# A change to a kernel

A Trainium2 kernel in raw Bass. Each change is traced through the code before it is run; then its result is given, and at the end why.

## The inputs

The reference program's inputs, by name, type and shape:

~~~text
dense_ctx: float32 [512, 16]
ids: int32 [512, 39]
tbl_0: float32 [1000, 16]
tbl_1: float32 [1000, 16]
tbl_2: float32 [1250, 16]
tbl_3: float32 [1000, 16]
tbl_4: float32 [1000, 16]
tbl_5: float32 [125000, 16]
tbl_6: float32 [125000, 16]
tbl_7: float32 [1000, 16]
tbl_8: float32 [1000, 16]
tbl_9: float32 [125000, 16]
tbl_10: float32 [12500, 16]
tbl_11: float32 [125000, 16]
tbl_12: float32 [1250, 16]
tbl_13: float32 [1000, 16]
tbl_14: float32 [12500, 16]
tbl_15: float32 [1000, 16]
tbl_16: float32 [1250, 16]
tbl_17: float32 [125000, 16]
tbl_18: float32 [12500, 16]
tbl_19: float32 [125000, 16]
tbl_20: float32 [1000, 16]
tbl_21: float32 [1000, 16]
tbl_22: float32 [1000, 16]
tbl_23: float32 [1000, 16]
tbl_24: float32 [1000, 16]
tbl_25: float32 [1000, 16]
tbl_26: float32 [1000, 16]
tbl_27: float32 [125000, 16]
tbl_28: float32 [1000, 16]
tbl_29: float32 [12500, 16]
tbl_30: float32 [1250, 16]
tbl_31: float32 [1000, 16]
tbl_32: float32 [125000, 16]
tbl_33: float32 [1000, 16]
tbl_34: float32 [1250, 16]
tbl_35: float32 [125000, 16]
tbl_36: float32 [12500, 16]
tbl_37: float32 [1250, 16]
tbl_38: float32 [1250, 16]
W_top1: float32 [208, 512]
b_top1: float32 [512]
W_top2: float32 [512, 256]
b_top2: float32 [256]
W_top3: float32 [256, 1]
L0_rec_W0: float32 [1521, 128]
L0_rec_W1: float32 [2496, 128]
~~~

## The kernel

This version passes the check below.

~~~python
from contextlib import ExitStack
import numpy as np
import concourse.bass as bass
from concourse import mybir
ALU = mybir.AluOpType
ACT = mybir.ActivationFunctionType
F32 = mybir.dt.float32
I32 = mybir.dt.int32
AX_X = mybir.AxisListType.X
P = 128
F = 39
D = 16
B = 512
NF1 = 64
L = 128
NC = 512
SIZES = [18] + [32] * 15 + [14]
CH = len(SIZES)
FIRST = [sum(SIZES[:c]) for c in range(CH)]
WIDTHS = [D * size for size in SIZES]
PARTS = 3
PICKED = 4
GATHERS = [6, 11, 11, 11] + [10] * 12 + [5]
IDS = sum(GATHERS)
IDS_AT = [sum(GATHERS[:c]) for c in range(CH)]
TAIL_P = PARTS * F
TAIL_F = 4
TAIL_ROWS = 10
TAIL_END = TAIL_P + TAIL_ROWS
FR = TAIL_F * TAIL_ROWS
DIGITS = "0123456789abcdefghijklmnopqrstuvwxyzABCD"
BLOCKS = (
    "fil1ua259Bh4qznxm6eDs7gv0ko8y3bAtdpwrcjCu0ts1b2768z3xBow4enlq5AgkC9drivjapfcDhmy"
    "6450rzw1Cbl2dhkoq3sBxu7iv8njAaD9epmycftgy0Azs1djg2nu3p45wmf6eq7Ccvit9DrlxakbBho8"
    "3021hlu4D5n6fvtBre8wm9Akiasdy7bqjxpocgCzc9613Cx2yeBsj4f5ziptA7lorvuh8makwq0bngDd"
    "0qprjc284d3yDwxe5vostl6Bg7kzn9fuAa1ibmCh9807qhjf3Agp4yx5slC2d6ow1tzaeuvrkbDBcinm"
    "0mondDv2zb3eglAhr5y76juCtws8i4f9Bqaxpkc10hige147aqAw2Bx3tmrosk6Dj8Cfpbn9ylvzduc5"
    "0ljkB1qntAc537p4vdmfgrz629xhs8iaDoCbueywyB1v52mquo3idkz7rDf6txg89Cahn0pblwjcsAe4"
    "df0exb851wsrn27ktC4uA6ph39ozjyBmagilqcvDvx0who1ruagkf2n34b9A5tjDeqiy6sB7pdCm8zlc"
    "0abclsp1mgej2iyAvC3n4oxf9u5kB6wht7zqdD8rh1ekq2topB836a04iArCn5dxDy7mjvgu9wlfszbc"
)
POS = 5
REST = POS - 1
HALF = P // 2
V = 8
HB = NF1 // (P // V)
PAIRS0 = [[(0, 1), (0, 2)], [(1, 2), (1, 3)], [(3, 0), (3, 2)]]
U0 = len(PAIRS0) + 1
U1 = POS * HB // 2
TILES0 = 2 * U0 - 1
TILES1 = POS * HB
L0_AT = [5, 0] + [3] * (CH - 3)
AHEAD = 4
ES = 3
WARM_UP = 11
RING = 4
XS = 2
H1, H2 = 512, 256
M1, M2 = H1 // P, H2 // P
DENSE = 16
LATE = FIRST[CH - 1]
COLS = [(0, LATE), (LATE, B)]
H1_AT, H2_AT, Y_AT, H1_DIRECT_AT = 4, 6, 8, 9
def tower(nc, ids, table_starts, x_index, x_row, h_row, row_key, dense_t, table, w0a, w0b, w1, wt1, b1, wt2, b2, wt3, out):
    with ExitStack() as ctx:
        def sb(name, shape, dt=F32):
            return ctx.enter_context(nc.sbuf_tensor(name, shape, dt))
        def bank(name):
            return ctx.enter_context(nc.psum_tensor(name, [P, NC], F32))
        def sem(name):
            return ctx.enter_context(nc.semaphore(name))
        ids_sb = sb("ids_sb", [P, IDS], I32)
        starts_sb = sb("starts_sb", [P, IDS], I32)
        rows_sb = sb("rows_sb", [P, IDS], I32)
        index_sb = sb("index_sb", [P, POS], I32)
        x_row_sb = sb("x_row_sb", [P, POS, P])
        h_row_sb = sb("h_row_sb", [P, HB, P])
        key_sb = sb("key_sb", [P, PARTS + 1])
        pick_x = sb("pick_x", [P, PARTS, POS, P])
        pick_h = sb("pick_h", [P, HB, P])
        zeros = sb("zeros", [P, NC])
        w0_ij = sb("w0_ij", [P, TILES0, L])
        w0_ji = sb("w0_ji", [P, TILES0, L])
        w0_sum = sb("w0_sum", [P, TILES0, L])
        w1_sb = sb("w1_sb", [P, TILES1, L])
        wt1_a = sb("wt1_a", [P, H1])
        wt1_b = sb("wt1_b", [P, H1])
        wt2_sb = sb("wt2_sb", [P, M1, H2])
        wt3_sb = sb("wt3_sb", [P, M2])
        b1_sb = sb("b1_sb", [P, M1])
        b2_sb = sb("b2_sb", [P, M2])
        e = sb("e", [P, ES, max(GATHERS) * D])
        x_pair = [nc.dram_tensor(f"x_pair{m}", [FR, sum(WIDTHS[2 * m:2 * m + 2])], F32, kind="Internal").ap()
                  if 2 * m >= PICKED else None for m in range((CH + 1) // 2)]
        x = sb("x", [P, XS, POS, 2 * NC])
        h_direct = sb("h_direct", [P, 2, NC])
        h = sb("h", [P, 2, HB, NC])
        prod = sb("prod", [P, RING, 2, NC])
        cur1 = sb("cur1", [P, 2, NC])
        zin_a = sb("zin_a", [P, B])
        zin_b = sb("zin_b", [P, B])
        h1_sb = sb("h1_sb", [P, M1, B])
        h2_sb = sb("h2_sb", [P, M2, B])
        y_sb = sb("y_sb", [1, B])
        acc0 = [bank(f"acc0_{n}") for n in range(2)]
        acc1 = [bank(f"acc1_{n}") for n in range(2)]
        h1_ps = [bank(f"h1_ps{n}") for n in range(M1)]
        h2_ps = acc0
        y_ps = acc1[CH % 2]
        warm_ps = acc1[0]
        h0_ps = h1_ps
        x_ps = [h1_ps + [acc1[1]], [acc1[1], acc0[1]] + h1_ps[:3], h1_ps[3:] + h1_ps[:3] + h1_ps[3:]]
        x_ps.append(x_ps[2])
        ids_in = sem("ids_in")
        index_in = sem("index_in")
        w0_in = sem("w0_in")
        w1_in = sem("w1_in")
        mlp_in = sem("mlp_in")
        rows_ready = sem("rows_ready")
        picks_in = sem("picks_in")
        picks_ready = sem("picks_ready")
        x_mm = [sem(f"x_mm{c}") for c in range(PICKED)]
        x_ready = [sem(f"x_ready{c}") for c in range(PICKED)]
        h0_mm = sem("h0_mm")
        h0_ready = sem("h0_ready")
        zeroed = sem("zeroed")
        gathered = [sem(f"gathered{s}") for s in range(ES)]
        x_stored = [sem(f"x_stored{s}") for s in range(ES)]
        x_in = [[sem(f"x_in{s}_{a}") for a in range(POS)] for s in range(XS)]
        h_in = [[sem(f"h_in{s}_{q}") for q in range(HB // 2)] for s in range(2)]
        w0_ready = sem("w0_ready")
        prod_ready = sem("prod_ready")
        contracted = sem("contracted")
        h_ready = sem("h_ready")
        cur1_ready = sem("cur1_ready")
        direct_summed = sem("direct_summed")
        cur1_summed = sem("cur1_summed")
        h1_mm = sem("h1_mm")
        h1_ready = sem("h1_ready")
        h2_mm = sem("h2_mm")
        h2_ready = sem("h2_ready")
        y_mm = sem("y_mm")
        y_ready = sem("y_ready")
        stored = sem("stored")
        block = ctx.enter_context(nc.Block())
        def unit0(c, k):
            return k if c == 0 else U0 + (c - 1) * (U0 + U1) + L0_AT[c - 1] + k
        def unit1(c, k):
            return U0 + c * (U0 + U1) + k + (U0 if c + 1 < CH and k >= L0_AT[c] else 0)
        def pair_at(c):
            return WIDTHS[c - 1] if c % 2 else 0
        def x_at(c):
            return x[:, c // 2 % XS, :, pair_at(c):pair_at(c) + WIDTHS[c]]
        def has_tail(c):
            return PARTS * GATHERS[c] < SIZES[c]
        def gathered_of(c):
            return 16 * sum(GATHERS[c % ES:c + 1:ES])
        def stored_of(c):
            return 16 * sum(PARTS + (2 if has_tail(n) else 0) for n in range(c % ES, c + 1, ES) if n >= PICKED)
        def loaded_of(m):
            return 16 * (m // XS)
        def spread_of(c):
            return H_IN * (c // 2 + c % 2)
        H_IN = 16 * 2
        MLP_IN = 8 * 16
        @block.sync
        def _(sp):
            sp.dma_start(ids_sb[:, :], ids).then_inc(ids_in, 16)
            sp.dma_start(index_sb[:, :], x_index).then_inc(index_in, 16)
            sp.dma_start(x_row_sb[:, :, :], x_row.broadcast_to([P, POS, P])).then_inc(picks_in, 16)
            sp.dma_start(key_sb[:, :], row_key).then_inc(picks_in, 16)
            sp.dma_start(h_row_sb[:, :, :], h_row.broadcast_to([P, HB, P])).then_inc(picks_in, 16)
            sp.dma_start(w1_sb[:, :, :], w1).then_inc(w1_in, 16)
            for c in range(PICKED, CH):
                sp.wait_ge(gathered[c % ES], gathered_of(c))
                rows = x_pair[c // 2][:, pair_at(c):pair_at(c) + WIDTHS[c]]
                for r in range(PARTS):
                    first = r * GATHERS[c] * D
                    width = min(GATHERS[c] * D, WIDTHS[c] - first)
                    sp.dma_start(rows[0:F, first:first + width],
                                 e[r * F:(r + 1) * F, c % ES, 0:width]).then_inc(x_stored[c % ES], 16)
                for n in range(2 if has_tail(c) else 0):
                    first = (PARTS * GATHERS[c] + n) * D
                    at = n * TAIL_F * D
                    sp.dma_start(
                        rows[:, first:first + D].rearrange("(j k) d -> j k d", k=TAIL_F),
                        e[TAIL_P:TAIL_END, c % ES, at:at + TAIL_F * D].rearrange("j (k d) -> j k d", d=D),
                    ).then_inc(x_stored[c % ES], 16)
            sp.wait_ge(y_ready, len(COLS))
            sp.dma_start(out, y_sb[:, :]).then_inc(stored, 16)
            sp.wait_ge(stored, 16)
        @block.gpsimd
        def _(pool):
            def gather(c, first, end):
                if c >= ES and first == 0:
                    if c - ES < PICKED:
                        pool.wait_ge(x_mm[c - ES], POS)
                    else:
                        pool.wait_ge(x_stored[c % ES], stored_of(c - ES))
                for k in range(first, end):
                    at_k = IDS_AT[c] + k
                    pool.indirect_dma_start(
                        out=e[:, c % ES, k * D:(k + 1) * D], out_offset=None, in_=table,
                        in_offset=bass.IndirectOffsetOnAxis(ap=rows_sb[:, at_k:at_k + 1], axis=0),
                    ).then_inc(gathered[c % ES], 16)
            def load_pair(m):
                chunks = range(2 * m, min(2 * m + 2, CH))
                for c in chunks:
                    pool.wait_ge(x_stored[c % ES], stored_of(c))
                pool.wait_ge(prod_ready, unit1(2 * (m - XS) + 1, U1 - 1) + 1)
                for a in range(POS):
                    pool.indirect_dma_start(
                        out=x[:, m % XS, a, 0:sum(WIDTHS[c] for c in chunks)], out_offset=None,
                        in_=x_pair[m][0:F, :],
                        in_offset=bass.IndirectOffsetOnAxis(ap=index_sb[:, a:a + 1], axis=0),
                    ).then_inc(x_in[m % XS][a], 16)
            pool.wait_ge(ids_in, 32)
            for n, cols in enumerate((slice(0, GATHERS[0]), slice(GATHERS[0], IDS))):
                nc.gpsimd.tensor_tensor(rows_sb[:, cols], ids_sb[:, cols], starts_sb[:, cols],
                                        ALU.add).then_inc(rows_ready, 1)
                pool.wait_ge(rows_ready, n + 1)
                if n == 0:
                    gather(0, 0, GATHERS[0])
            for c in range(1, PICKED + 2):
                gather(c, 0, GATHERS[c])
            gather(PICKED + 2, 0, AHEAD)
            pool.wait_ge(index_in, 16)
            for m in range(PICKED // 2, (CH + 1) // 2):
                load_pair(m)
                for c in (2 * m + 2, 2 * m + 3):
                    if c < CH:
                        gather(c, AHEAD if c % 2 == 0 else 0, GATHERS[c])
                if 2 * m + 4 < CH:
                    gather(2 * m + 4, 0, AHEAD)
        @block.tensor
        def _(pe):
            def contract0(c, k):
                if k == 0 and c >= 2:
                    pe.wait_ge(h_ready, c - 1)
                u = unit0(c, k)
                pe.wait_ge(prod_ready, u + 1)
                for n in range(2 if k < U0 - 1 else 1):
                    t = 2 * k + n
                    ins = nc.tensor.matmul(acc0[c % 2][:, 0:WIDTHS[c]], w0_sum[:, t, :],
                                           prod[:, u % RING, n, 0:WIDTHS[c]],
                                           start=(t == 0), stop=(t == TILES0 - 1))
                ins.then_inc(contracted, 1)
            def contract1(c, k):
                if k == 0 and c >= 2:
                    pe.wait_ge(cur1_ready, c - 1)
                u = unit1(c, k)
                pe.wait_ge(prod_ready, u + 1)
                for n in range(2):
                    t = 2 * k + n
                    ins = nc.tensor.matmul(acc1[c % 2][:, 0:WIDTHS[c]], w1_sb[:, t, :],
                                           prod[:, u % RING, n, 0:WIDTHS[c]],
                                           start=(t == 0), stop=(t == TILES1 - 1))
                ins.then_inc(contracted, 1)
            def mlp_h1(part, half):
                lo, hi = COLS[part]
                last = CH if part else CH - 1
                pe.wait_ge(cur1_summed if half else direct_summed, last)
                for m in range(M1):
                    cols = slice(m * P, (m + 1) * P)
                    w, z = ((wt1_a, zin_a), (wt1_b, zin_b))[half]
                    ins = nc.tensor.matmul(h1_ps[m][:, lo:hi], w[:, cols], z[:, lo:hi],
                                           start=(half == 0), stop=(half == 1))
                    if half:
                        ins.then_inc(h1_mm, 1)
            def mlp_h2(part):
                lo, hi = COLS[part]
                for k in range(M1):
                    pe.wait_ge(h1_ready, part * M1 + k + 1)
                    for m in range(M2):
                        ins = nc.tensor.matmul(h2_ps[m][:, lo:hi], wt2_sb[:, k, m * P:(m + 1) * P],
                                               h1_sb[:, k, lo:hi], start=(k == 0), stop=(k == M1 - 1))
                        if k == M1 - 1:
                            ins.then_inc(h2_mm, 1)
            def mlp_y(part):
                lo, hi = COLS[part]
                for m in range(M2):
                    pe.wait_ge(h2_ready, part * M2 + m + 1)
                    ins = nc.tensor.matmul(y_ps[0:1, lo:hi], wt3_sb[:, m:m + 1], h2_sb[:, m, lo:hi],
                                           start=(m == 0), stop=(m == M2 - 1))
                ins.then_inc(y_mm, 1)
            def pick(c):
                pe.wait_ge(gathered[c % ES], gathered_of(c))
                for a in range(POS):
                    if c == 1 and a >= 2:
                        pe.wait_ge(h0_ready, a - 1)
                    if c >= 2 and a == 0:
                        pe.wait_ge(x_ready[c - 1], POS)
                    if c >= 2 and a == POS - 1:
                        pe.wait_ge(x_ready[c], 1)
                    for r in range(PARTS):
                        first = r * GATHERS[c] * D
                        width = min(GATHERS[c] * D, WIDTHS[c] - first)
                        ins = nc.tensor.matmul(x_ps[c][a][:, first:first + width], pick_x[:, r, a, :],
                                               e[:, c % ES, 0:width], start=True, stop=True)
                    ins.then_inc(x_mm[c], 1)
            pe.wait_ge(zeroed, 1)
            for n in range(WARM_UP):
                nc.tensor.matmul(warm_ps[:, :], zeros[:, 0:P], zeros[:, :], start=True, stop=True)
            pe.wait_ge(picks_ready, PARTS + 1)
            pick(0)
            pe.wait_ge(w0_ready, 1)
            for k in range(U0):
                contract0(0, k)
            pe.wait_ge(x_ready[0], POS)
            pe.wait_ge(h_ready, 1)
            for b in range(HB):
                nc.tensor.matmul(h0_ps[b][:, 0:WIDTHS[0]], pick_h[:, b, :], h_direct[:, 0, 0:WIDTHS[0]],
                                 start=True, stop=True).then_inc(h0_mm, 1)
            pe.wait_ge(w1_in, 16)
            for c in range(CH):
                if c == 2:
                    pick(3)
                for k in range(U1):
                    if c + 1 < CH and k == L0_AT[c]:
                        if c < 2:
                            pick(c + 1)
                            pe.wait_ge(x_ready[c + 1], POS)
                        for k0 in range(U0):
                            contract0(c + 1, k0)
                    contract1(c, k)
                    if c == CH - 1:
                        if k == H1_AT:
                            pe.wait_ge(mlp_in, MLP_IN)
                            mlp_h1(0, 0)
                            mlp_h1(0, 1)
                        if k == H2_AT:
                            pe.wait_ge(h_ready, CH)
                            mlp_h2(0)
                        if k == Y_AT:
                            pe.wait_ge(cur1_ready, CH - 1)
                            mlp_y(0)
                        if k == H1_DIRECT_AT:
                            pe.wait_ge(h1_ready, M1)
                            mlp_h1(1, 0)
            mlp_h1(1, 1)
            pe.wait_ge(h2_ready, M2)
            mlp_h2(1)
            pe.wait_ge(y_ready, 1)
            mlp_y(1)
        @block.scalar
        def _(act):
            act.dma_start(starts_sb[:, :], table_starts).then_inc(ids_in, 16)
            act.dma_start(w0_ij[:, :, :], w0a).then_inc(w0_in, 16)
            act.dma_start(w0_ji[:, :, :], w0b).then_inc(w0_in, 16)
            act.wait_ge(zeroed, 3)
            act.dma_start(wt1_a[0:DENSE, :], wt1[NF1 + L:, :]).then_inc(mlp_in, 16)
            act.dma_start(wt1_a[NF1:P, :], wt1[0:NF1, :]).then_inc(mlp_in, 16)
            act.dma_start(wt1_b[:, :], wt1[NF1:NF1 + L, :]).then_inc(mlp_in, 16)
            act.dma_start(zin_a[0:DENSE, :], dense_t).then_inc(mlp_in, 16)
            act.dma_start(wt2_sb[:, :, :], wt2.rearrange("(m p) n -> p m n", p=P)).then_inc(mlp_in, 16)
            act.dma_start(wt3_sb[:, :], wt3).then_inc(mlp_in, 16)
            act.dma_start(b1_sb[:, :], b1).then_inc(mlp_in, 16)
            act.dma_start(b2_sb[:, :], b2).then_inc(mlp_in, 16)
            def take_h(c):
                act.wait_ge(contracted, unit0(c, U0 - 1) + 1)
                if c >= 2:
                    act.wait_ge(direct_summed, c - 1)
                    if c == 2:
                        act.wait_ge(h0_mm, HB)
                    else:
                        for q in range(HB // 2):
                            act.wait_ge(h_in[c % 2][q], spread_of(c - 2))
                nc.scalar.activation(h_direct[:, c % 2, 0:WIDTHS[c]], acc0[c % 2][:, 0:WIDTHS[c]], ACT.Relu
                                     ).then_inc(h_ready, 1)
                act.wait_ge(h_ready, c + 1)
                if c == 0:
                    for b in range(HB):
                        act.wait_ge(h0_mm, b + 1)
                        nc.scalar.activation(h[:, 0, b, 0:WIDTHS[0]], h0_ps[b][:, 0:WIDTHS[0]], ACT.Copy
                                             ).then_inc(h0_ready, 1)
                    return
                if c >= 2:
                    act.wait_ge(prod_ready, unit1(c - 2, U1 - 1) + 1)
                for b in range(HB):
                    rows = h_direct[b * P // V:(b + 1) * P // V, c % 2, 0:WIDTHS[c]]
                    act.dma_start(h[:, c % 2, b, 0:WIDTHS[c]],
                                  rows.unsqueeze(1).broadcast_to([P // V, V, WIDTHS[c]])
                                  ).then_inc(h_in[c % 2][b // 2], 16)
            def take_cur1(c):
                act.wait_ge(contracted, unit1(c, U1 - 1) + 1)
                if c >= 2:
                    act.wait_ge(cur1_summed, c - 1)
                nc.scalar.activation(cur1[:, c % 2, 0:WIDTHS[c]], acc1[c % 2][:, 0:WIDTHS[c]], ACT.Relu
                                     ).then_inc(cur1_ready, 1)
            def mlp(part):
                lo, hi = COLS[part]
                for m in range(M1):
                    act.wait_ge(h1_mm, part * M1 + m + 1)
                    nc.scalar.activation(h1_sb[:, m, lo:hi], h1_ps[m][:, lo:hi], ACT.Relu,
                                         bias=b1_sb[:, m:m + 1]).then_inc(h1_ready, 1)
                for m in range(M2):
                    act.wait_ge(h2_mm, part * M2 + m + 1)
                    nc.scalar.activation(h2_sb[:, m, lo:hi], h2_ps[m][:, lo:hi], ACT.Relu,
                                         bias=b2_sb[:, m:m + 1]).then_inc(h2_ready, 1)
                act.wait_ge(y_mm, part + 1)
                nc.scalar.activation(y_sb[:, lo:hi], y_ps[0:1, lo:hi], ACT.Copy).then_inc(y_ready, 1)
            def take_x(c):
                for a in range(POS):
                    act.wait_ge(x_mm[c], a + 1)
                    nc.scalar.activation(x_at(c)[:, a, :], x_ps[c][a][:, 0:WIDTHS[c]], ACT.Copy
                                         ).then_inc(x_ready[c], 1)
            take_x(0)
            take_h(0)
            for c in range(CH):
                if c + 1 < CH:
                    if c + 1 < PICKED:
                        take_x(c + 1)
                    take_h(c + 1)
                else:
                    act.wait_ge(mlp_in, MLP_IN)
                    mlp(0)
                take_cur1(c)
            mlp(1)
        @block.vector
        def _(dve):
            def room(u):
                if u >= RING:
                    dve.wait_ge(contracted, u - RING + 1)
            def product0(c, k):
                for a in ((0, 1, 2), (3,), (), (REST,))[k]:
                    if c < PICKED:
                        dve.wait_ge(x_ready[c], a + 1)
                    elif c % 2 == 0:
                        dve.wait_ge(x_in[c // 2 % XS][a], loaded_of(c // 2))
                u = unit0(c, k)
                room(u)
                if k < U0 - 1:
                    (own, first), (_, second) = PAIRS0[k]
                    others = x_at(c)[:, first:second + 1:second - first, :]
                    nc.vector.tensor_tensor(
                        prod[:, u % RING, :, 0:WIDTHS[c]],
                        x_at(c)[:, own, :].unsqueeze(1).broadcast_to([P, 2, WIDTHS[c]]), others,
                        ALU.mult).then_inc(prod_ready, 1)
                else:
                    rest = x_at(c)[:, REST, :]
                    nc.vector.tensor_tensor(prod[0:HALF, u % RING, 0, 0:WIDTHS[c]], rest[0:HALF, :],
                                            rest[0:HALF, :], ALU.mult)
                    nc.vector.tensor_tensor(prod[HALF:P, u % RING, 0, 0:WIDTHS[c]], x_at(c)[HALF:P, 0, :],
                                            rest[HALF:P, :], ALU.mult).then_inc(prod_ready, 1)
            def product1(c, k):
                q, a = divmod(k, POS)
                if a == 0 and c == 0:
                    dve.wait_ge(h0_ready, 2 * q + 2)
                elif a == 0:
                    dve.wait_ge(h_in[c % 2][q], spread_of(c))
                u = unit1(c, k)
                room(u)
                nc.vector.tensor_tensor(
                    prod[:, u % RING, :, 0:WIDTHS[c]],
                    x_at(c)[:, a, :].unsqueeze(1).broadcast_to([P, 2, WIDTHS[c]]),
                    h[:, c % 2, 2 * q:2 * q + 2, 0:WIDTHS[c]], ALU.mult).then_inc(prod_ready, 1)
            def sum_direct(c):
                dve.wait_ge(h_ready, c + 1)
                nc.vector.tensor_reduce(zin_a[NF1:P, FIRST[c]:FIRST[c] + SIZES[c]],
                                        h_direct[NF1:P, c % 2, 0:WIDTHS[c]].rearrange("p (b d) -> p b d", d=D),
                                        AX_X, ALU.add).then_inc(direct_summed, 1)
            def sum_cur1(c):
                dve.wait_ge(cur1_ready, c + 1)
                nc.vector.tensor_reduce(zin_b[:, FIRST[c]:FIRST[c] + SIZES[c]],
                                        cur1[:, c % 2, 0:WIDTHS[c]].rearrange("p (b d) -> p b d", d=D),
                                        AX_X, ALU.add).then_inc(cur1_summed, 1)
            nc.vector.memset(zeros[:, :], 0.0).then_inc(zeroed, 1)
            nc.vector.memset(wt1_a[:, :], 0.0).then_inc(zeroed, 1)
            nc.vector.memset(zin_a[:, :], 0.0).then_inc(zeroed, 1)
            dve.wait_ge(picks_in, 48)
            for n in range(PARTS):
                nc.vector.tensor_scalar(pick_x[:, n, :, :], x_row_sb[:, :, :], key_sb[:, n:n + 1], None,
                                        ALU.is_equal).then_inc(picks_ready, 1)
            nc.vector.tensor_scalar(pick_h[:, :, :], h_row_sb[:, :, :], key_sb[:, PARTS:], None,
                                    ALU.is_equal).then_inc(picks_ready, 1)
            dve.wait_ge(w0_in, 32)
            nc.vector.tensor_tensor(w0_sum[:, :, :], w0_ij[:, :, :], w0_ji[:, :, :],
                                    ALU.add).then_inc(w0_ready, 1)
            for k in range(U0):
                product0(0, k)
            for c in range(CH):
                for k in range(U1):
                    if c + 1 < CH and k == L0_AT[c]:
                        for k0 in range(U0):
                            product0(c + 1, k0)
                    product1(c, k)
                    if k == 1:
                        if c == 0:
                            dve.wait_ge(mlp_in, MLP_IN)
                        sum_direct(c)
                    if k == 3 and c > 0:
                        sum_cur1(c - 1)
            sum_cur1(CH - 1)
def blocks():
    return np.array([DIGITS.index(s) for s in BLOCKS]).reshape(P, POS)
def layer0_rows(rows):
    ij = np.full((P, TILES0), F * F)
    ji = np.full((P, TILES0), F * F)
    pairs = [[pair] * P for pair in sum(PAIRS0, [])] + [[(REST, REST)] * HALF + [(0, REST)] * HALF]
    taken = set()
    for t in range(TILES0):
        for p in range(P):
            a, b = pairs[t][p]
            i, j = rows[p, a], rows[p, b]
            if max(i, j) < F and frozenset((i, j)) not in taken:
                taken.add(frozenset((i, j)))
                ij[p, t] = i * F + j
                ji[p, t] = j * F + i if i != j else F * F
    assert len(taken) == F * (F + 1) // 2
    return ij, ji
def layer1_rows(rows):
    p = np.arange(P)
    at = np.full((P, TILES1), F * NF1)
    for t in range(TILES1):
        q, a, n = t // (2 * POS), t % (2 * POS) // 2, t % 2
        i, j = rows[:, a], (2 * q + n) * (P // V) + p // V
        at[:, t] = np.where(i < F, i * NF1 + j, F * NF1)
    assert len(set(at[at < F * NF1])) == F * NF1 == (at < F * NF1).sum()
    return at
def by_gather(a):
    columns = []
    for c in range(CH):
        size, gathers = SIZES[c], GATHERS[c]
        of_chunk = a[FIRST[c]:FIRST[c] + size]
        out = np.zeros((P, gathers), a.dtype)
        for r in range(PARTS):
            samples = of_chunk[r * gathers:(r + 1) * gathers]
            out[r * F:(r + 1) * F, :len(samples)] = samples.T
        for n, sample in enumerate(of_chunk[PARTS * gathers:]):
            last = np.zeros(FR, a.dtype)
            last[:F] = sample
            out[TAIL_P:TAIL_END, n * TAIL_F:(n + 1) * TAIL_F] = last.reshape(TAIL_ROWS, TAIL_F)
        columns.append(out)
    return np.concatenate(columns, 1)
def row_keys():
    key = np.full((P, PARTS + 1), -1)
    for r in range(PARTS):
        key[r * F:(r + 1) * F, r] = np.arange(F)
    key[:, PARTS] = np.arange(P)
    return key.astype(np.float32)
def with_zero_row(w):
    return np.concatenate([w, np.zeros((1, w.shape[1]), w.dtype)])
def kernel(**inputs):
    import concourse.bacc as bacc
    from concourse.bass_utils import run_bass_kernel_spmd
    a = {k: np.ascontiguousarray(v) for k, v in inputs.items()}
    rows = blocks()
    w0 = with_zero_row(a["L0_rec_W0"])
    ij, ji = layer0_rows(rows)
    tables = [a[f"tbl_{f}"] for f in range(F)]
    starts = np.cumsum([0] + [len(t) for t in tables[:-1]]).astype(np.int32)
    arrays = {
        "ids": by_gather(a["ids"]),
        "table_starts": by_gather(np.broadcast_to(starts, (B, F))),
        "x_index": np.where(rows < F, rows, 0).astype(np.int32),
        "x_row": np.where(rows < F, rows, 0).T.astype(np.float32)[None],
        "h_row": (np.arange(HB)[:, None] * (P // V) + np.arange(P) // V).astype(np.float32)[None],
        "row_key": row_keys(),
        "dense_t": np.ascontiguousarray(a["dense_ctx"].T),
        "table": np.concatenate(tables),
        "w0a": w0[ij],
        "w0b": w0[ji],
        "w1": with_zero_row(a["L0_rec_W1"])[layer1_rows(rows)],
        "wt1": a["W_top1"],
        "b1": np.ascontiguousarray(a["b_top1"].reshape(M1, P).T),
        "wt2": a["W_top2"],
        "b2": np.ascontiguousarray(a["b_top2"].reshape(M2, P).T),
        "wt3": np.ascontiguousarray(a["W_top3"].reshape(M2, P).T),
    }
    nc = bacc.Bacc("TRN2", target_bir_lowering=False, num_devices=1)
    t = {k: nc.dram_tensor(k, v.shape, mybir.dt.from_np(v.dtype), kind="ExternalInput").ap()
         for k, v in arrays.items()}
    out = nc.dram_tensor("y", (1, B), F32, kind="ExternalOutput").ap()
    tower(nc, t["ids"], t["table_starts"], t["x_index"], t["x_row"], t["h_row"],
          t["row_key"], t["dense_t"], t["table"],
          t["w0a"], t["w0b"], t["w1"], t["wt1"], t["b1"], t["wt2"], t["b2"], t["wt3"], out)
    r = run_bass_kernel_spmd(nc, [arrays], core_ids=[0])
    return r.results[0]["y"].reshape(B, 1)
~~~

## The check

Each version is built for the chip and then run in the instruction-level simulator with its race detector on. The run must end, and the outputs must be finite and agree with the reference within bounds. A version can fail by a data race, a semaphore race, a deadlock, NaN or inf, wrong values, a read of memory that it has not written, or a refusal by the build. The simulator fills memory that was never written with NaN and refuses most reads of bytes that still belong to an earlier tile.

## Change 1, to the kernel above

~~~diff
--- before.py
+++ after.py
@@ -49,7 +49,8 @@
 U1 = POS * HB // 2
 TILES0 = 2 * U0 - 1
 TILES1 = POS * HB
-L0_AT = [5, 0] + [3] * (CH - 3)
+L0_AT = [5, 0] + [1] * (CH - 3)
+HALVES = [(0, P // 2), (P // 2, P)]
 AHEAD = 4
 ES = 3
 WARM_UP = 11
@@ -102,15 +103,16 @@
         h1_sb = sb("h1_sb", [P, M1, B])
         h2_sb = sb("h2_sb", [P, M2, B])
         y_sb = sb("y_sb", [1, B])
-        acc0 = [bank(f"acc0_{n}") for n in range(2)]
-        acc1 = [bank(f"acc1_{n}") for n in range(2)]
-        h1_ps = [bank(f"h1_ps{n}") for n in range(M1)]
+        acc0 = [bank(f"acc0_{half}") for half in range(2)]
+        acc1 = [[bank(f"acc1_{n}_{half}") for half in range(2)] for n in range(2)]
+        spare = [bank(f"spare{n}") for n in range(2)]
+        h1_ps = spare + acc1[CH % 2]
         h2_ps = acc0
-        y_ps = acc1[CH % 2]
-        warm_ps = acc1[0]
-        h0_ps = h1_ps
-        x_ps = [h1_ps + [acc1[1]], [acc1[1], acc0[1]] + h1_ps[:3], h1_ps[3:] + h1_ps[:3] + h1_ps[3:]]
-        x_ps.append(x_ps[2])
+        y_ps = acc0[0]
+        warm_ps = acc1[0][1]
+        h0_ps = acc1[1] + spare
+        x_ps = [acc1[1] + spare + acc1[0][:1], acc0 + acc1[1] + spare[:1], spare[::-1] + acc1[1] + spare[1:],
+                spare + acc1[0] + spare[:1]]
         ids_in = sem("ids_in")
         index_in = sem("index_in")
         w0_in = sem("w0_in")
@@ -131,6 +133,8 @@
         w0_ready = sem("w0_ready")
         prod_ready = sem("prod_ready")
         contracted = sem("contracted")
+        h_added = sem("h_added")
+        cur1_added = sem("cur1_added")
         h_ready = sem("h_ready")
         cur1_ready = sem("cur1_ready")
         direct_summed = sem("direct_summed")
@@ -235,26 +239,28 @@
         @block.tensor
         def _(pe):
             def contract0(c, k):
-                if k == 0 and c >= 2:
-                    pe.wait_ge(h_ready, c - 1)
+                if k == 0 and c >= 1:
+                    pe.wait_ge(h_added, c)
                 u = unit0(c, k)
                 pe.wait_ge(prod_ready, u + 1)
                 for n in range(2 if k < U0 - 1 else 1):
                     t = 2 * k + n
-                    ins = nc.tensor.matmul(acc0[c % 2][:, 0:WIDTHS[c]], w0_sum[:, t, :],
-                                           prod[:, u % RING, n, 0:WIDTHS[c]],
-                                           start=(t == 0), stop=(t == TILES0 - 1))
+                    for half, (lo, hi) in enumerate(HALVES):
+                        ins = nc.tensor.matmul(acc0[half][:, 0:WIDTHS[c]], w0_sum[lo:hi, t, :],
+                                               prod[lo:hi, u % RING, n, 0:WIDTHS[c]],
+                                               start=(t == 0), stop=(t == TILES0 - 1))
                 ins.then_inc(contracted, 1)
             def contract1(c, k):
                 if k == 0 and c >= 2:
-                    pe.wait_ge(cur1_ready, c - 1)
+                    pe.wait_ge(cur1_added, c - 1)
                 u = unit1(c, k)
                 pe.wait_ge(prod_ready, u + 1)
                 for n in range(2):
                     t = 2 * k + n
-                    ins = nc.tensor.matmul(acc1[c % 2][:, 0:WIDTHS[c]], w1_sb[:, t, :],
-                                           prod[:, u % RING, n, 0:WIDTHS[c]],
-                                           start=(t == 0), stop=(t == TILES1 - 1))
+                    for half, (lo, hi) in enumerate(HALVES):
+                        ins = nc.tensor.matmul(acc1[c % 2][half][:, 0:WIDTHS[c]], w1_sb[lo:hi, t, :],
+                                               prod[lo:hi, u % RING, n, 0:WIDTHS[c]],
+                                               start=(t == 0), stop=(t == TILES1 - 1))
                 ins.then_inc(contracted, 1)
             def mlp_h1(part, half):
                 lo, hi = COLS[part]
@@ -314,7 +320,9 @@
             pe.wait_ge(w1_in, 16)
             for c in range(CH):
                 if c == 2:
+                    pe.wait_ge(cur1_added, 1)
                     pick(3)
+                    pe.wait_ge(x_ready[3], 4)
                 for k in range(U1):
                     if c + 1 < CH and k == L0_AT[c]:
                         if c < 2:
@@ -326,21 +334,21 @@
                     if c == CH - 1:
                         if k == H1_AT:
                             pe.wait_ge(mlp_in, MLP_IN)
+                            pe.wait_ge(cur1_added, CH - 1)
                             mlp_h1(0, 0)
                             mlp_h1(0, 1)
                         if k == H2_AT:
-                            pe.wait_ge(h_ready, CH)
+                            pe.wait_ge(h_added, CH)
                             mlp_h2(0)
                         if k == Y_AT:
-                            pe.wait_ge(cur1_ready, CH - 1)
                             mlp_y(0)
                         if k == H1_DIRECT_AT:
                             pe.wait_ge(h1_ready, M1)
                             mlp_h1(1, 0)
             mlp_h1(1, 1)
             pe.wait_ge(h2_ready, M2)
+            pe.wait_ge(y_ready, 1)
             mlp_h2(1)
-            pe.wait_ge(y_ready, 1)
             mlp_y(1)
         @block.scalar
         def _(act):
@@ -357,15 +365,8 @@
             act.dma_start(b1_sb[:, :], b1).then_inc(mlp_in, 16)
             act.dma_start(b2_sb[:, :], b2).then_inc(mlp_in, 16)
             def take_h(c):
-                act.wait_ge(contracted, unit0(c, U0 - 1) + 1)
-                if c >= 2:
-                    act.wait_ge(direct_summed, c - 1)
-                    if c == 2:
-                        act.wait_ge(h0_mm, HB)
-                    else:
-                        for q in range(HB // 2):
-                            act.wait_ge(h_in[c % 2][q], spread_of(c - 2))
-                nc.scalar.activation(h_direct[:, c % 2, 0:WIDTHS[c]], acc0[c % 2][:, 0:WIDTHS[c]], ACT.Relu
+                act.wait_ge(h_added, c + 1)
+                nc.scalar.activation(h_direct[:, c % 2, 0:WIDTHS[c]], h_direct[:, c % 2, 0:WIDTHS[c]], ACT.Relu
                                      ).then_inc(h_ready, 1)
                 act.wait_ge(h_ready, c + 1)
                 if c == 0:
@@ -382,10 +383,8 @@
                                   rows.unsqueeze(1).broadcast_to([P // V, V, WIDTHS[c]])
                                   ).then_inc(h_in[c % 2][b // 2], 16)
             def take_cur1(c):
-                act.wait_ge(contracted, unit1(c, U1 - 1) + 1)
-                if c >= 2:
-                    act.wait_ge(cur1_summed, c - 1)
-                nc.scalar.activation(cur1[:, c % 2, 0:WIDTHS[c]], acc1[c % 2][:, 0:WIDTHS[c]], ACT.Relu
+                act.wait_ge(cur1_added, c + 1)
+                nc.scalar.activation(cur1[:, c % 2, 0:WIDTHS[c]], cur1[:, c % 2, 0:WIDTHS[c]], ACT.Relu
                                      ).then_inc(cur1_ready, 1)
             def mlp(part):
                 lo, hi = COLS[part]
@@ -454,6 +453,30 @@
                     prod[:, u % RING, :, 0:WIDTHS[c]],
                     x_at(c)[:, a, :].unsqueeze(1).broadcast_to([P, 2, WIDTHS[c]]),
                     h[:, c % 2, 2 * q:2 * q + 2, 0:WIDTHS[c]], ALU.mult).then_inc(prod_ready, 1)
+            def add_h(c):
+                dve.wait_ge(contracted, unit0(c, U0 - 1) + 1)
+                if c >= 2:
+                    dve.wait_ge(direct_summed, c - 1)
+                if c == 2:
+                    dve.wait_ge(h0_mm, HB)
+                elif c > 2:
+                    for q in range(HB // 2):
+                        dve.wait_ge(h_in[c % 2][q], spread_of(c - 2))
+                nc.vector.tensor_tensor(h_direct[:, c % 2, 0:WIDTHS[c]], acc0[0][:, 0:WIDTHS[c]],
+                                        acc0[1][:, 0:WIDTHS[c]], ALU.add).then_inc(h_added, 1)
+            def add_cur1(c):
+                dve.wait_ge(contracted, unit1(c, U1 - 1) + 1)
+                if c >= 2:
+                    dve.wait_ge(cur1_summed, c - 1)
+                nc.vector.tensor_tensor(cur1[:, c % 2, 0:WIDTHS[c]], acc1[c % 2][0][:, 0:WIDTHS[c]],
+                                        acc1[c % 2][1][:, 0:WIDTHS[c]], ALU.add).then_inc(cur1_added, 1)
+            def add_behind(u):
+                for n in range(1, CH):
+                    if unit0(n, U0 - 1) + RING == u:
+                        add_h(n)
+                for n in range(CH - 1):
+                    if unit1(n, U1 - 1) + RING == u:
+                        add_cur1(n)
             def sum_direct(c):
                 dve.wait_ge(h_ready, c + 1)
                 nc.vector.tensor_reduce(zin_a[NF1:P, FIRST[c]:FIRST[c] + SIZES[c]],
@@ -478,18 +501,22 @@
                                     ALU.add).then_inc(w0_ready, 1)
             for k in range(U0):
                 product0(0, k)
+            add_h(0)
             for c in range(CH):
                 for k in range(U1):
                     if c + 1 < CH and k == L0_AT[c]:
                         for k0 in range(U0):
                             product0(c + 1, k0)
+                            add_behind(unit0(c + 1, k0))
                     product1(c, k)
+                    add_behind(unit1(c, k))
                     if k == 1:
                         if c == 0:
                             dve.wait_ge(mlp_in, MLP_IN)
                         sum_direct(c)
-                    if k == 3 and c > 0:
+                    if k == (3 if c + 1 < CH else 4) and c > 0:
                         sum_cur1(c - 1)
+            add_cur1(CH - 1)
             sum_cur1(CH - 1)
 def blocks():
     return np.array([DIGITS.index(s) for s in BLOCKS]).reshape(P, POS)
~~~

### Trace

1. Hunks in order.
- `L0_AT` becomes `[5, 0] + [1] * (CH - 3)`; `HALVES` splits the partitions into 0-63 and 64-127.
- PSUM: two `acc0` banks (one per half), four `acc1`, two `spare`; `h1_ps`, `y_ps`, `warm_ps`, `h0_ps` and `x_ps` are re-aliased.
- New semaphores `h_added`, `cur1_added`.
- `contract0`/`contract1`: K=64 matmul pairs, one bank per half, with new waits.
- PE: waits around `pick(3)` and in the MLP tail move.
- ACT: `take_h`/`take_cur1` now Relu in place in SBUF after the added semaphores.
- DVE: `add_h`, `add_cur1`, `add_behind`; calls are placed after products; `sum_cur1` moves to k=4 in the last chunk.

2. Constants: HB = 64//16 = 4, U0 = 4, U1 = 10, CH = 17, RING = 4. PSUM has 2 + 4 + 2 = 8 full 2 KiB banks, which is exactly the space. `L0_AT` has 2 + 14 = 16 entries, one for each c+1 < 17. Space closes.

3. Matmul halves. `w0_sum[lo:hi, t, :]` and `prod[lo:hi, ...]` both start at partition 0 or 64, legal row tiles. The Trainium skill's PSUM page says different row tiles may not write the same bank at once; `acc0[half]` and `acc1[c % 2][half]` give each half its own bank. Each bank has its own `start=(t == 0)`. The increment sits on the second half's last matmul, and the tensor page says matmuls complete in program order. This closes.

4. Aliases at the start. `x_ps[0]` is acc1_1_0, acc1_1_1, spare0, spare1, acc1_0_0. `h0_ps` reuses the first four after `x_ready[0]` reaches 5. `pick(1)` writes acc0_0 and acc0_1 for a=0,1: was `add_h(0)` finished? PE passed `h_ready >= 1`, which follows `h_added >= 1`. For a=2,3,4 the waits on `h0_ready` 1, 2, 3 cover acc1_1_0, acc1_1_1, spare0. `pick(2)` waits on `x_ready[1] >= 5`; `x_ps[2]` is spare1, spare0, acc1_1_0, acc1_1_1, spare1, the last behind `x_ready[2] >= 1`. `pick(3)` uses spare and acc1[0]; `pe.wait_ge(cur1_added, 1)` guards acc1[0], and `pe.wait_ge(x_ready[3], 4)` guards it before `contract1(2, 0)`. Banks close, provided the waits can be met.

5. Operands of the new adds. `nc.vector.tensor_tensor(h_direct..., acc0[0]..., acc0[1]..., ALU.add)` takes two tensor inputs from PSUM; `add_cur1` does the same. The Trainium skill's PSUM page says a VectorE instruction may take at most one, and that with two the second reads as zeros with no error. On the chip the second half's sum would be lost. No printed line shows the builder refusing the form, so this is a likely wrong value, with a refusal possible. It stands as one fault; whether the run reaches an output is the next question.

6. Where the adds fall on DVE, first trips. `add_h(0)` follows the four `product0(0, k)`, and PE contracts those units without needing `h_added`. Next, unit0(1,3) = 4 + 0 + 5 + 3 = 12, so `add_h(1)` comes after unit 16. unit1(0,8) = 4 + 8 + 4 = 16, so it follows `product1(0, 8)`. Good: `take_h(1)` gets `h_added >= 2` before chunk 1 needs h.
unit1(0,9) = 4 + 9 + 4 = 17, so `add_cur1(0)` comes after unit 21. unit0(2,3) = 4 + 14 + 0 + 3 = 21. So `add_cur1(0)` follows `product0(2, 3)`, inside c=1, k=0 because `L0_AT[1]` is 0.

7. Can DVE reach that point? `product0(2, 0)` has c=2 < PICKED=4, so it executes `dve.wait_ge(x_ready[c], a + 1)` for a=0,1,2, that is `x_ready[2]` up to 3. That semaphore is incremented only in ACT's `take_x(2)`. The ACT order from its loop is: `take_x(0)`, `take_h(0)`; then c=0: `take_x(1)`, `take_h(1)`, `take_cur1(0)`; then c=1: `take_x(2)`, `take_h(2)`, `take_cur1(1)`. Thus `take_x(2)` stands behind `take_cur1(0)`.
`take_cur1(0)` now begins with `act.wait_ge(cur1_added, c + 1)`, `cur1_added >= 1`. The first increment of `cur1_added` is in `add_cur1(0)`, which DVE issues after `product0(2, 3)`.
The cycle: DVE at `product0(2, 0)` waits for `x_ready[2]`; ACT at `take_cur1(0)` waits for `cur1_added`; DVE is the only engine that raises it, later in its own program.

8. Is there another source or an earlier call? `add_behind` runs after each product from unit 4 on, testing equality with u. For u = 18 (`product0(2, 0)`) nothing has been added yet, and units 5 to 17 match only 16 for `add_h(1)`. `add_cur1(CH - 1)` at the end handles n=16 only. The engine waits block their own queues in program order, so ACT cannot skip ahead to `take_x(2)`. Before the change `take_cur1(0)` waited on `contracted` at unit 17 + 1 = 18, which PE reached with no help from those DVE products; that removed wait was what kept the order acyclic. PE is no way out: at c=1, k=0 it does `pick(2)` and then waits `x_ready[2] >= 5`; in fact `pick(2)` itself stalls at its last position on `x_ready[2] >= 1`.

9. Remaining places. Middle trip c=2: unit0(3,3) = 36, so `add_h(3)` comes at unit 40 = unit1(2,4). unit1(2,9) = 45, so `add_cur1(2)` comes at unit 49 = unit0(4,2). From chunk 4 on x comes from `x_in` instead of ACT, so the same cycle would not recur there. The last trip: unit1(15,9) = 227, `add_cur1(15)` at 231 = unit1(16,3), before `sum_cur1(15)` at k=4, which explains the moved constant. MLP tail: `h1_ps` uses spare and acc1[1], free after `cur1_added >= 16`; `y_ps` aliases `h2_ps[0]`, and `mlp_y` waits `h2_ready` first while `mlp_h2(1)` waits `y_ready >= 1`. These close.

10. Weighing. The wait cycle at chunk 2 is met on every schedule, early in the run, and no output is ever stored. The two-PSUM-input adds are a second fault: the first one executes before the hang but produces finite data, and would only come first if the builder refuses it. The forecast is a hang, with DVE on `x_ready[2]` and ACT on `cur1_added`.

Verdict before the run: it deadlocks (chance of passing: 2 in 100).

### Result

The version was refused by the build.

~~~text
AssertionError: tensor_tensor: in0 and in1 cannot both be in PSUM; an instruction reads at most one non-scalar input from PSUM (copy one to SBUF first)
  line 601, in kernel: tower(nc, t["ids"], t["table_starts"], t["x_index"], t["x_row"], t["h_row"],
  line 418, in tower: @block.vector
  line 504, in _: add_h(0)
  line 465, in add_h: nc.vector.tensor_tensor(h_direct[:, c % 2, 0:WIDTHS[c]], acc0[0][:, 0:WIDTHS[c]],
~~~

## Trying a fix

Step 5 found this: line 465's `add_h(0)` gives `tensor_tensor` `acc0[0]` and `acc0[1]`, both PSUM; `add_cur1` repeats it. Each needs one half copied to SBUF, then a waited add. Step 7's hidden hang needs `take_x(2)` ahead of `take_cur1(0)`; `take_x(3)` likewise precedes `take_cur1(1)`.

~~~diff
--- before.py
+++ after.py
@@ -136,4 +136,6 @@
         h_added = sem("h_added")
         cur1_added = sem("cur1_added")
+        h_copied = sem("h_copied")
+        cur1_copied = sem("cur1_copied")
         h_ready = sem("h_ready")
         cur1_ready = sem("cur1_ready")
@@ -406,9 +408,10 @@
             take_x(0)
             take_h(0)
+            take_x(1)
             for c in range(CH):
                 if c + 1 < CH:
-                    if c + 1 < PICKED:
-                        take_x(c + 1)
                     take_h(c + 1)
+                    if c + 2 < PICKED:
+                        take_x(c + 2)
                 else:
                     act.wait_ge(mlp_in, MLP_IN)
@@ -463,5 +466,8 @@
                     for q in range(HB // 2):
                         dve.wait_ge(h_in[c % 2][q], spread_of(c - 2))
-                nc.vector.tensor_tensor(h_direct[:, c % 2, 0:WIDTHS[c]], acc0[0][:, 0:WIDTHS[c]],
+                nc.vector.tensor_copy(h_direct[:, c % 2, 0:WIDTHS[c]], acc0[0][:, 0:WIDTHS[c]]
+                                      ).then_inc(h_copied, 1)
+                dve.wait_ge(h_copied, c + 1)
+                nc.vector.tensor_tensor(h_direct[:, c % 2, 0:WIDTHS[c]], h_direct[:, c % 2, 0:WIDTHS[c]],
                                         acc0[1][:, 0:WIDTHS[c]], ALU.add).then_inc(h_added, 1)
             def add_cur1(c):
@@ -469,5 +475,8 @@
                 if c >= 2:
                     dve.wait_ge(cur1_summed, c - 1)
-                nc.vector.tensor_tensor(cur1[:, c % 2, 0:WIDTHS[c]], acc1[c % 2][0][:, 0:WIDTHS[c]],
+                nc.vector.tensor_copy(cur1[:, c % 2, 0:WIDTHS[c]], acc1[c % 2][0][:, 0:WIDTHS[c]]
+                                      ).then_inc(cur1_copied, 1)
+                dve.wait_ge(cur1_copied, c + 1)
+                nc.vector.tensor_tensor(cur1[:, c % 2, 0:WIDTHS[c]], cur1[:, c % 2, 0:WIDTHS[c]],
                                         acc1[c % 2][1][:, 0:WIDTHS[c]], ALU.add).then_inc(cur1_added, 1)
             def add_behind(u):
~~~

Each add now reads one PSUM half; its copy follows the old buffer waits, and `h_copied` or `cur1_copied` reaches c + 1 first. The new ACT order also breaks a cycle at chunk 3, where `add_cur1(1)` follows unit 35 but `product0(3, 0)` is unit 33. `take_h(2)` still precedes `take_x(3)`, so unit 32 gets its h. The remaining risks are the bank aliases and 64-partition matmuls; a pass is likely. Chance of passing: 84 in 100.

The patched version passed the check.

The run confirms that the patched version builds and passes the check; it was not run on a chip. The patch cures the fault and keeps the two-bank split. Neither the copies nor the ACT reorder was tested alone, so the hang is unproven by a run. The cost is two extra VectorE copies per chunk, and `take_cur1(0)` and `take_cur1(1)` now follow later `take_x` calls. Calling `add_cur1(0)` before `product0(2, 0)` and `add_cur1(1)` before `product0(3, 0)` on DVE would be another way out of the two cycles. In "line 465's `add_h(0)`", the call is line 504; line 465 is the `tensor_tensor`.

## Why change 1 failed

A VectorE instruction takes at most one tensor input from PSUM. The rule comes from the message and agrees with the Trainium skill's PSUM page. Before change 1 no add was needed: one bank held the whole sum of a contraction, and one `nc.scalar.activation` with `ACT.Relu` read it as its only tensor input.

On a chip. The build refuses this version, so no program exists and nothing reaches a chip.

The trace in hindsight. Step 5 reached the faulty lines and the limit, then called them "a likely wrong value, with a refusal possible". It ranked a wrong value above a refusal, although no printed line shows the builder letting the form through. Both operands are static and visibly PSUM, and the check's own list includes a refusal by the build. Step 10 then ranked a run-time hang first, although a refusal precedes any run. Its claim that the first add "executes before the hang" is therefore false.

The cycle of steps 6 to 8 recounts correctly in the printed code, but no run showed it. Step 9 missed its twin at chunk 3, which the try's forecast names: the `x_ready[3]` that `product0(3, 0)` waits for comes after `take_cur1(1)` on ACT. The patched version has neither cycle, because `take_x(2)` and `take_x(3)` each come before the `take_cur1` that blocked them.

To carry over. Count the PSUM tensor inputs of each VectorE instruction that a change writes, such as the add of an accumulation split into two banks; a pointer scalar does not count. Two in one instruction is a build refusal here, and it ranks before any deadlock that needs a run.
